# A change to a kernel

A Trainium2 kernel in raw Bass. Each change is traced through the code before it is run; then its result is given, and at the end why.

## The inputs

From the reference program:

~~~python
kernel_name = 'mk_prb_d1_jaxref_r4_40b166'
_drawn_inputs = setup_inputs
def setup_inputs(seed: int=0):
    np.random.seed(seed)
    _w = jnp.asarray
    def _L0_attn_setup():
        import jax, jax.numpy as jnp
        import numpy as np
        import math
        FACTOR = 1
        key = jax.random.key(seed)
        x = jax.random.normal(key, (8, 128, 1024), dtype=jnp.float32)
        return {'x': x}
    _L0_attn_in = _L0_attn_setup()
    def _L0_ffn_setup():
        import jax, jax.numpy as jnp
        import numpy as np
        _TRIPLES = [(1, 2, 3), (1, 4, 5), (1, 7, 6), (2, 4, 6), (2, 5, 7), (3, 4, 7), (3, 6, 5)]
        def _oct_struct():
            S = np.zeros((8, 8, 8), np.float32)
            S[0, 0, 0] = 1.0
            for i in range(1, 8):
                S[0, i, i] = 1.0
                S[i, 0, i] = 1.0
                S[i, i, 0] = -1.0
            for a, b, c in _TRIPLES:
                for x, y, z in ((a, b, c), (b, c, a), (c, a, b)):
                    S[x, y, z] = 1.0
                    S[y, x, z] = -1.0
            return jnp.asarray(S)
        S_OCT = _oct_struct()
        N_EMBD = 1024
        HIDDEN = 2732
        def ternary_dequant(W):
            scale = jnp.mean(jnp.abs(W))
            Wq = scale * jnp.clip(jnp.round(W / scale), -1.0, 1.0)
            return W + jax.lax.stop_gradient(Wq - W)
        def oct_ternary_linear(xp, W):
            Wq = ternary_dequant(W)
            M = jnp.einsum('jik,jod->koid', S_OCT, Wq)
            return jnp.einsum('...id,koid->...ko', xp, M)
        key = jax.random.key(seed)
        k1, k2, k3, k4 = jax.random.split(key, 4)
        B, T = (2, 512)
        d8, h8 = (N_EMBD // 8, HIDDEN // 8)
        std_in = 1.0 / np.sqrt(N_EMBD)
        std_h = 1.0 / np.sqrt(HIDDEN)
        return {'x': jax.random.normal(k1, (B, T, N_EMBD), jnp.float32), 'w_gate': jax.random.normal(k2, (8, h8, d8), jnp.float32) * std_in, 'w_up': jax.random.normal(k3, (8, h8, d8), jnp.float32) * std_in, 'w_down': jax.random.normal(k4, (8, d8, h8), jnp.float32) * std_h}
    _L0_ffn_in = _L0_ffn_setup()
    _d = {'L0_attn_x': _L0_attn_in['x'], 'L0_ffn_w_gate': _L0_ffn_in['w_gate'], 'L0_ffn_w_up': _L0_ffn_in['w_up'], 'L0_ffn_w_down': _L0_ffn_in['w_down']}
    _x0 = _d['L0_attn_x']
    _d['L0_attn_x'] = jax.random.normal(jax.random.fold_in(jax.random.key(seed), 1), (1, 2048, 1024), dtype=_x0.dtype)
    del _x0
    return _d
def setup_inputs(seed=0):
    import zlib
    import numpy as np
    out = dict(_drawn_inputs(seed))
    spreads = {}
    factors = {}
    for name, (base, spread) in spreads.items():
        noise = np.random.default_rng([zlib.crc32(name.encode()), seed]).standard_normal(out[name].shape)
        drawn = base * np.exp(spread * noise) if base else spread * noise
        out[name] = jnp.asarray(drawn.astype(out[name].dtype))
    for name, factor in factors.items():
        out[name] = (out[name] * factor).astype(out[name].dtype)
    return out
~~~

## The kernel

This version passes the check below. Parts that the changes do not touch are left out, as marked.

~~~python
def octonion_ffn_attention_kernel(nc, x, w_gate, w_up, w_down, dft, lag, out):
    import concourse.bass as bass
    from concourse import mybir
    from contextlib import ExitStack
    F32, F16, I32 = mybir.dt.float32, mybir.dt.float16, mybir.dt.int32
    ALU, ACT, AX = mybir.AluOpType, mybir.ActivationFunctionType, mybir.AxisListType
    P = 128
    ROWS, D = x.shape
    NJ, HB, DB = w_gate.shape
    NC = 3
    CH = -(-HB // NC)
    WIDE = tuple(len(range(c, HB, NC)) for c in range(NC))
    T = 256
    NT = T // P
    G = ROWS // T
# ... lines 16 to 18 left out
    XS = 512.0
    HS = 2.0 ** -7
# ... lines 21 to 23 left out
    NL = lag.shape[2]
    NQ = dft.shape[1]
# ... lines 26 to 32 left out
                     ((0, 0, 15), (0, 11, 8), (1, 1, 9), (1, 10, 14), (2, 4, 13), (2, 15, 10), (3, 5, 11), (3, 14, 12)))
    DOWN_TERMS = (((0, 20, 2), (0, 23, 7), (1, 16, 1), (1, 17, 5), (2, 18, 3), (2, 21, 4), (3, 19, 6), (3, 22, 0)),
                  ((0, 21, 2), (0, 24, 4), (1, 19, 0), (1, 20, 7), (2, 22, 5), (2, 23, 1), (3, 18, 6), (3, 25, 3)))
# ... lines 36 to 45 stand in the diff
            units += [("G", g, c, 0)]
            if c == 1 or c == 2 and g < G - 1:
                units += [("N", g - 1, c - 1)]
            units += [("U", g, c, 0)]
            if c and g < G - 1:
                units += [("X", g + 1, c - 1)]
            units += [("G", g, c, 1), ("U", g, c, 1)]
            if c == 2 and g < G - 1:
                units += [("F", g + 1)]
# ... lines 55 to 64 stand in the diff
    halves, free_after = {}, {(G - 1, NC - 1): [("U", G - 2, NC - 1, 1)]}
    spare = [(i, None) for i in range(8)]
    for u in units:
# ... lines 68 to 74 left out
    sum_at, var_at, rstd_at, norm_at, dot_at = {}, {}, {}, {}, {}
    for g in range(2, G):
        a, b = g - 2, g - 1
        sum_at[place["F", b]], sum_at[place["G", b, 0, 0]] = (g, 0), (g, 1)
# ... lines 79 to 94 stand in the diff
    for _, g, t in n_no:
        z_at[place["N", g, t] + (t if g == G - 1 else 1 if t == 0 else 2 if g == G - 2 else 3)] = (g, t)
    bound_at = place["N", G - 1, 1]
    ctx = ExitStack()
    with ctx:
        def sb(name, shape, dt):
            return ctx.enter_context(nc.sbuf_tensor(name, shape, dt))
        def sem(name):
# ... lines 103 to 109 stand in the diff
        hs = sb("hs", [CH, 8, T], F32)
        pk = sb("pk", [P, 2, 2, T], F32)
        bd = sb("bd", [P, 2, 2, T], F32)
# ... lines 113 to 117 left out
        pw = sb("pw", [P, NQ, T], F16)
        dft_sb = sb("dft_sb", [P, NQ, NQ * P], F16)
        lag_sb = sb("lag_sb", [P, NQ, NL], F16)
        ident = sb("ident", [P, P], F32)
        ones = sb("ones", [P, P], F32)
        few = sb("few", [P, 24], F32)
# ... lines 124 to 129 stand in the diff
        r0 = sb("r0", [P, NT], F32)
        rr = sb("rr", [P, NT], F32)
        rs = sb("rs", [P, NTILE], F32)
# ... lines 133 to 140 left out
        stage = [raw[:, 7168:7168 + NJ * NC * DB], raw[:, 10240:10240 + NJ * NC * DB], raw[:, 13312:13312 + NJ * HB]]
        up_stage = [stage[m].rearrange("p (j c d) -> p j c d", j=NJ, c=NC) for m in range(2)]
        down_stage = stage[2].rearrange("p (j h) -> p j h", j=NJ)
# ... lines 144 to 150 stand in the diff
        slow_corr = slow[:, 2 * D:3 * D]
        slow_w = slow[:, 3 * D:4 * D]
# ... lines 153 to 159 left out
        acc = ctx.enter_context(nc.psum_tensor("acc", [P, 4, 2, 512], F32))
        def bank_pair(n, rows=P):
            return acc[0:rows, n % 4, :, :]
        x_in = [sem(f"x_in{t}") for t in range(NT)]; zx_in = [sem(f"zx_in{t}") for t in range(NT)]
        w_in = [sem(f"w_in{m}") for m in range(3)]; tab_in = sem("tab_in"); out_st = sem("out_st")
        const_done = sem("const_done"); pchain = sem("pchain"); zeroed = sem("zeroed"); row_zero = sem("row_zero"); padded = sem("padded"); table_in = sem("table_in")
        abs_done = [sem(f"abs_done{m}") for m in range(3)]
        total_mm = sem("total_mm"); total_read = sem("total_read"); thr_done = [sem(f"thr_done{m}") for m in range(3)]
        wt_mm = sem("wt_mm"); sign_done = sem("sign_done"); tern_done = sem("tern_done"); pairs_done = sem("pairs_done")
# ... lines 169 to 175 stand in the diff
        newton = sem("newton"); ln_done = sem("ln_done"); norm_done = sem("norm_done"); dot_done = sem("dot_done")
        power_done = sem("power_done"); bound_done = sem("bound_done"); z_done = sem("z_done"); tail_mult = sem("tail_mult"); tail_high = sem("tail_high"); tail_odd = sem("tail_odd"); tail_pair = sem("tail_pair"); tail_sum = sem("tail_sum"); tail_ready = sem("tail_ready"); out_done = sem("out_done")
        chain = sem("chain"); flag_sum = sem("flag_sum"); flag_done = sem("flag_done"); dve_tick = sem("dve_tick")
        s_sem = {n: sem("slow_" + n) for n in ("x_in", "ex_in", "dve", "act", "st", "ob")}
        s_lag = sem("slow_lag"); s_add = sem("slow_add")
# ... lines 181 to 183 left out
        def operand(g, c, t, form, level):
            rows = slice(0, WIDE[c])
# ... lines 186 to 200 left out
        def _(sp):
# ... lines 202 to 213 left out
            def load_x(g):
                sp.wait_ge(x_mm, x_no["X", g - 1, 1] + 1)
                sp.wait_ge(dot_done, NT * g)
                for t in range(NT):
                    sp.dma_start(xr[:, t, :], x_rows[NT * g + t, :, :]).then_inc(x_in[t], 16)
# ... lines 219 to 225 stand in the diff
                for t in range(NT):
                    k = NT * g + t
                    sp.wait_ge(out_done, k + 1)
                    sp.dma_start(out_rows[k, :, :], zx[:, t, :]).then_inc(out_st, 16)
# ... lines 230 to 237 left out
        def _(pe):
# ... lines 239 to 257 left out
            def gate_up(n, u, which):
                kind, g, c, Y = u
                wm = wg if kind == "G" else wu
                first = True
                if which == 0:
                    seen = set()
                    for i, (s, slot, form) in enumerate(UP_SPECTRAL[Y]):
                        for level in range(2):
                            last = nc.tensor.matmul(acc[:, n % 4, s // 2, T * (s % 2):T * (s % 2 + 1)], wm[:, c, slot, :],
                                                    xop[:, g % 2, form, level, :], start=s // 2 not in seen, stop=i % 4 == 3 and level == 1)
                            seen.add(s // 2)
                    last.then_inc(spec_mm, 1)
                else:
                    for i, (s, slot, form) in enumerate(UP_TERMS[Y]):
                        for level in range(2):
# ... lines 273 to 278 stand in the diff
                seen = set()
                for c in chunks:
                    if which == 0:
                        pe.wait_ge(h_ready, min(u_no["U", g, c, 1] + 1, LAST))
                        if u_no["U", g, c, 1] == LAST:
                            pe.wait_ge(tail_ready, t + 1)
                    for Y in range(2):
                        for i, (s, slot, form) in enumerate(table[Y]):
                            for level in range(2):
                                at = T * (s % 2) + P * Y
                                last = nc.tensor.matmul(acc[:, n % 4, s // 2, at:at + P], operand(g, c, t, form, level),
# ... lines 290 to 294 left out
            for n in range(N + 2):
                if n < N:
                    u = units[n]
                    kind = u[0]
                    owners = [units[i] for i in range(n - 4, -1, -4) if units[i][0] != "-"]
# ... lines 300 to 317 stand in the diff
                            down(n, u, 0, (0, 1))
                            pe.wait_ge(tail_ready, NT)
                            down(n + 1, units[n + 1], 0, (0,))
# ... lines 321 to 323 left out
                    elif kind == "X":
                        pe.wait_ge(norm_done, NT * u[1] + NT)
                        for i in range(4):
                            for t in range(NT):
                                j = 2 * i + u[2]
                                last = nc.tensor.transpose(acc[:, n % 4, i // 2, T * (i % 2) + P * t:T * (i % 2) + P * (t + 1)],
# ... lines 330 to 342 left out
                    elif kind == "T":
                        _, m, c = u
                        if c == 0:
                            pe.wait_ge(w_in[m], 64 if m < 2 else 16)
                        for j in range(NJ):
                            if m < 2:
                                src, rows, cols = up_stage[m][0:WIDE[c], j, c, :], P, WIDE[c]
                            else:
                                src, rows, cols = down_stage[:, j, c:c + NC * (WIDE[c] - 1) + 1:NC], WIDE[c], DB
                            last = nc.tensor.transpose(acc[0:rows, n % 4, j // 4, P * (j % 4):P * (j % 4) + cols], src,
                                                       ident[0:src.shape[0], 0:src.shape[0]])
                        last.then_inc(wt_mm, 1)
# ... lines 355 to 378 stand in the diff
                if lo == 96:
                    act.wait_ge(row_zero, 1)
                act.dma_start(stage[0][lo:hi, :].rearrange("p (j e) -> p j e", j=NJ),
                              w_gate[:, NC * lo:NC * hi, :].rearrange("j (p c) d -> p j (c d)", c=NC)).then_inc(w_in[0], 16)
# ... lines 383 to 387 left out
            def row_sum(g, t):
                k = NT * g + t
                act.wait_ge(x_in[t], 16 * (g + 1))
                if k:
                    act.wait_ge(sum_done, k)
                if g:
                    act.wait_ge(var_done, NT * g)
                nc.scalar.activation(junk[:, :], xr[:, t, :], ACT.Copy, accum_out=sm[:, k:k + 1]).then_inc(sum_done, 1)
                if t == NT - 1:
                    act.wait_ge(sum_done, k + 1)
                    nc.scalar.activation(nm[:, NT * g:NT * g + NT], sm[:, NT * g:NT * g + NT], ACT.Copy, scale=-1.0 / D).then_inc(mean_done, 1)
            def row_var(g, t):
                k = NT * g + t
                act.wait_ge(mean_done, g + 1)
                act.wait_ge(sum_done, NT * g + NT)
                if k:
                    act.wait_ge(var_done, k)
                nc.scalar.activation(junk[:, :], xr[:, t, :], ACT.Square, bias=nm[:, k:k + 1], accum_out=vr[:, k:k + 1]).then_inc(var_done, 1)
# ... lines 406 to 409 left out
            def absolute(m):
# ... lines 411 to 418 left out
                else:
                    act.wait_ge(abs_done[1], 1)
                    nc.scalar.activation(abs_junk[:, 0:NJ * HB], stage[2], ACT.Abs, accum_out=asum[:, 2, 0:1]).then_inc(abs_done[2], 1)
            def signs(n, u):
                _, m, c = u
                k = t_no[u]
                rows, cols = (P, WIDE[c]) if m < 2 else (WIDE[c], DB)
# ... lines 426 to 433 stand in the diff
                                         ACT.Sign, bias=thr[0:rows, m:m + 1]).then_inc(sign_done, 1)
            def eights(u):
# ... lines 436 to 450 stand in the diff
                    normalise(norm_at[n], 1)
                if n in z_at:
# ... lines 453 to 456 left out
                if n in round_at:
                    u = round_at[n]
                    _, g, c, Y = u
# ... lines 460 to 466 left out
                    nc.scalar.activation(half_of(g, c, NJ + 4 * Y, 0), by_tile(sums), ACT.Copy).then_inc(hhs_done if m < LAST else tail_high, 1)
                if 3 <= n < N + 3 and units[n - 3][0] == "U":
                    u = units[n - 3]
# ... lines 470 to 475 stand in the diff
                        act.wait_ge(tail_pair, 2)
                        h = last_h
                    for v in free_after[g, c]:
                        act.wait_ge(term_mm, prod_no[v] + 1)
                    nc.scalar.activation(half_of(g, c, 4 * Y, 0), by_tile(h), ACT.Copy).then_inc(hhi_done, 1)
# ... lines 481 to 484 left out
                if n < N:
                    u = units[n]
                    kind = u[0]
                    if u == ("T", 0, 0):
                        row_sum(0, 0)
                        row_sum(0, 1)
                        row_var(0, 0)
# ... lines 492 to 498 stand in the diff
                        pair = bank_pair(n)
                        if kind == "X":
                            act.wait_ge(x_mm, x_no[u] + 1)
                            nc.scalar.activation(pk[:, q % 2, :, :], pair[:, :, T:2 * T], ACT.Copy, scale=XS).then_inc(copied, 1)
# ... lines 503 to 509 stand in the diff
                        act.wait_ge(dft_mm, f_no[u] + 1)
# ... lines 511 to 548 stand in the diff
            act.wait_ge(flag_done, 1)
            rows_left = act.value_load(flag[0:1, 0:1])
# ... lines 551 to 563 left out
        def _(dve):
            count = [0]
            def link(ins):
                count[0] += 1
                ins.then_inc(chain, 1)
                dve.wait_ge(chain, count[0])
# ... lines 570 to 574 left out
            def thresholds(n, m):
                dve.wait_ge(total_mm, m + 1)
                nc.vector.tensor_reduce(tot[:, m:m + 1], acc[:, n % 4, 0, 0:2], AX.X, ALU.add).then_inc(total_read, 1)
                dve.wait_ge(total_read, m + 1)
                nc.vector.tensor_scalar_mul(thr[:, m:m + 1], tot[:, m:m + 1], 0.5 / N_W).then_inc(thr_done[m], 1)
                dve.wait_ge(thr_done[m], 1)
# ... lines 581 to 606 stand in the diff
                nc.vector.tensor_tensor(s[:, 0:3:2, :, :], two[:, :, 0, :, :], two[:, :, 1, :, :], ALU.add)
                nc.vector.tensor_tensor(s[:, 1:4:2, :, :], two[:, :, 0, :, :], two[:, :, 1, :, :], ALU.subtract).then_inc(pairs_done, 1)
                dve.wait_ge(pairs_done, k + 1)
                for op, (a, alu) in enumerate(((0, ALU.add), (0, ALU.subtract), (1, ALU.add), (1, ALU.subtract))):
                    if m < 2:
                        dst = (wg, wu)[m][:, c, 4 * op:4 * op + 4, 0:cols].rearrange("p (b v) d -> p b v d", b=2)
                    else:
                        dst = wd[0:rows, 4 * op:4 * op + 4, c, :].rearrange("p (b v) d -> p b v d", b=2)
                    last = nc.vector.tensor_tensor(dst, s[:, a:a + 1, :, :].broadcast_to([rows, 2, 2, cols]), s[:, 2:4, :, :], alu)
                last.then_inc(slots_done, 1)
            def dot(g, t):
                k = NT * g + t
                dve.wait_ge(norm_done, NT * g + NT)
                if k:
                    dve.wait_ge(dot_done, k)
                nc.vector.scalar_tensor_tensor(dj[:, :], xr[:, t, 0:D // 2], 1.0, xr[:, t, D // 2:D], ALU.mult, ALU.mult,
                                               accum_out=dots[:, k:k + 1]).then_inc(dot_done, 1)
# ... lines 624 to 641 left out
            def first_adds(n, u):
                kind, q = u[0], quad_no[u]
                (p0, p1, p2, _), (o1, o3), (b, d) = quad_parts(n, u)
                if kind == "X" and u[2] == 1:
                    b, d = d, b
                dve.wait_ge(copied, q + 1)
                if q >= 2:
                    dve.wait_ge(y_done, 4 * q - 4)
                if kind == "X":
                    nc.vector.scalar_tensor_tensor(b, p2, XS, o3, ALU.mult, ALU.add).then_inc(l1_done, 1)
                    dve.wait_ge(xlo_done, x_no[u] + 1)
                    nc.vector.scalar_tensor_tensor(p1, p0, XS, o1, ALU.mult, ALU.subtract).then_inc(l1_done, 1)
                    nc.vector.scalar_tensor_tensor(d, p2, XS, o3, ALU.mult, ALU.subtract).then_inc(l1_done, 1)
                    dve.wait_ge(l1_done, 4 * q + 2)
                    nc.vector.scalar_tensor_tensor(p0, p0, XS, o1, ALU.mult, ALU.add).then_inc(l1_done, 1)
                else:
                    nc.vector.tensor_tensor(b, p2, o3, ALU.add).then_inc(l1_done, 1)
                    nc.vector.tensor_tensor(p1, p0, o1, ALU.subtract).then_inc(l1_done, 1)
                    nc.vector.tensor_tensor(d, p2, o3, ALU.subtract).then_inc(l1_done, 1)
                    dve.wait_ge(l1_done, 4 * q + 2)
                    nc.vector.tensor_tensor(p0, p0, o1, ALU.add).then_inc(l1_done, 1)
# ... lines 663 to 728 left out
            for n in range(N + 2):
                u = units[n] if n < N else ("",)
                kind = u[0]
                if kind == "X":
                    four = bank_pair(n).rearrange("p b (i t) -> p (b i) t", t=T)
                    at = 4 * u[2]
                    dve.wait_ge(xhi_done, x_no[u] + 1)
                    nc.vector.scalar_tensor_tensor(xop[:, u[1] % 2, at:at + 4, 1, :], four, XS, xop[:, u[1] % 2, at:at + 4, 0, :], ALU.mult, ALU.subtract).then_inc(xlo_done, 1)
                if u == ("T", 0, 0):
                    dve.wait_ge(w_in[0], 64)
                    half = NJ * NC * DB // 2
                    nc.vector.tensor_reduce(asum[0:CH, 0, 0:1], stage[0][0:CH, 0:half], AX.X, ALU.add, apply_absolute_value=True).then_inc(abs_done[0], 1)
                    dve.wait_ge(ln_done, 1)
                    nc.vector.tensor_scalar(xr[:, 1, :], xr[:, 1, :], nm[:, 1:2], rs[:, 1:2], ALU.add, ALU.mult).then_inc(norm_done, 1)
# ... lines 743 to 764 stand in the diff
                        most = D - DB
                        dve.wait_ge(term_mm, prod_no[v] + 1)
                        dve.wait_ge(z_done, n_no[v] + 1)
                        nc.vector.scalar_tensor_tensor(res[:, 0:most], pair[:, 0:most], osc[:, :], res[:, 0:most], ALU.mult, ALU.add)
                        nc.vector.scalar_tensor_tensor(res[:, most:D], pair[:, most:D], nosc[:, :], res[:, most:D], ALU.mult, ALU.add).then_inc(out_done, 1)
                    elif v[0] == "F":
# ... lines 771 to 798 stand in the diff
            rows_left = dve.value_load(flag[0:1, 0:1])
            with dve.If(rows_left > 0):
# ... lines 801 to 853 left out
        def _(pool):
# ... lines 855 to 864 left out
            def rstd(g):
# ... lines 866 to 879 left out
                nc.gpsimd.tensor_tensor(rs[:, two], r0[:, :], rr[:, :], ALU.mult).then_inc(newton, 1)
                pool.wait_ge(newton, 6 * g + 6)
# ... lines 882 to 887 stand in the diff
                _, g, c, Y = u
                if m in rstd_at:
                    rstd(rstd_at[m])
                h = hx[0:CH, m % 4, :, :]
                pool.wait_ge(h_done, m + 1)
# ... lines 893 to 911 left out
    L, P = 1024, 128
# ... lines 913 to 935 left out
~~~

## The check

Each version is built for the chip and then run in the instruction-level simulator with its race detector on. The run must end, and the outputs must be finite and agree with the reference within bounds. A version can fail by a data race, a semaphore race, a deadlock, NaN or inf, wrong values, a read of memory that it has not written, or a refusal by the build. The simulator fills memory that was never written with NaN and refuses most reads of bytes that still belong to an earlier tile.

## Change 1, to the kernel above

~~~diff
--- before.py
+++ after.py
@@ -36,10 +36,18 @@
     UP_EIGHTS = ((16, 0, 1, 1), (17, 1, 3, -1), (20, 4, 2, 1), (22, 6, 2, -1))
     DOWN_EIGHTS = ((16, 0, 4, 1), (20, 4, 2, -1), (22, 6, 2, 1), (24, 0, 2, -1))
     NS, NSD = 24, 26
-    units = [("T", 0, 0), ("S", 0), ("X", 0, 0), ("X", 0, 1), ("T", 1, 0), ("S", 1)]
-    units += [("G", 0, 0, 0), ("G", 0, 0, 1), ("U", 0, 0, 0), ("U", 0, 0, 1), ("T", 0, 1), ("T", 1, 1), ("F", 0)]
-    units += [("G", 0, 1, 0), ("U", 0, 1, 0), ("G", 0, 1, 1), ("U", 0, 1, 1), ("T", 0, 2), ("T", 1, 2)]
-    units += [("X", 1, 0), ("S", 2), ("X", 1, 1)]
+    DIRECTS = 2
+    product = {(0, i): (i, 1) for i in range(NJ)}
+    product.update({(i, 0): (i, 1) for i in range(NJ)})
+    product.update({(i, i): (0, -1) for i in range(1, NJ)})
+    for a, b, c in ((1, 2, 3), (1, 4, 5), (1, 7, 6), (2, 4, 6), (2, 5, 7), (3, 4, 7), (3, 6, 5)):
+        for i, j, k in ((a, b, c), (b, c, a), (c, a, b)):
+            product[i, j], product[j, i] = (k, 1), (k, -1)
+    DIRECT = [sorted(((k // 2, j, 4 * (i % 2) + i // 2 + (NJ if (sign < 0) != (k == 6) else 0)) for (j, i), (k, sign) in product.items() if k % 2 == Y),
+                     key=lambda e: (e[2] // 8, e[2] // 4, e[0])) for Y in range(2)]
+    units = [("T", 0, 0), ("S", 0), ("X", 0, 0), ("X", 0, 1), ("G", 0, 0, 0), ("G", 0, 0, 1), ("T", 1, 0), ("S", 1)]
+    units += [("U", 0, 0, 0), ("F", 0), ("T", 0, 1), ("U", 0, 0, 1), ("T", 1, 1), ("G", 0, 1, 0), ("X", 1, 0), ("G", 0, 1, 1), ("X", 1, 1)]
+    units += [("U", 0, 1, 0), ("T", 0, 2), ("T", 1, 2), ("U", 0, 1, 1), ("S", 2)]
     units += [("G", 0, 2, 0), ("U", 0, 2, 0), ("G", 0, 2, 1), ("U", 0, 2, 1), ("F", 1), ("T", 2, 0), ("T", 2, 1), ("T", 2, 2)]
     for g in range(1, G):
         for c in range(NC):
@@ -55,10 +63,14 @@
     units += [("N", G - 2, 1)] + [("-", i) for i in range(4)] + [("N", G - 1, 0), ("N", G - 1, 1), ("-", 4), ("R",)]
     N = len(units)
     place = {u: n for n, u in enumerate(units)}
-    def rank(kinds):
-        return {u: i for i, u in enumerate(u for u in units if u[0] in kinds)}
+    def is_direct(u):
+        return u[0] in "GU" and u[1] == 0 and u[2] < DIRECTS or u[0] == "T" and u[1] < 2 and u[2] < DIRECTS
+    def rank(kinds, direct=(False, True)):
+        return {u: i for i, u in enumerate(u for u in units if u[0] in kinds and is_direct(u) in direct)}
     prod_no = rank("GUN")
-    quad_no = rank("GUNX")
+    sums_no = rank("GUN", (False,))
+    quad_no = rank("GUNX", (False,))
+    late_no, eights_no = rank("T", (True,)), rank("T", (False,))
     x_no, f_no, t_no, s_no = rank("X"), rank("F"), rank("T"), rank("S")
     g_no, u_no, n_no = rank("G"), rank("U"), rank("N")
     LAST = len(u_no) - 1
@@ -79,16 +91,24 @@
         var_at[place["U", b, 0, 0]], var_at[place["G", b, 0, 1]] = (g, 0), (g, 1)
         rstd_at[u_no["U", b, 0, 0]] = g
         norm_at[place["N", b - 1, 0]] = g
-    dot_at[place["T", 1, 0]], dot_at[place["S", 1]] = (0, 0), (0, 1)
-    sum_at[place["U", 0, 0, 1]], sum_at[place["T", 0, 1]] = (1, 0), (1, 1)
-    var_at[place["T", 1, 1]], var_at[place["F", 0]] = (1, 0), (1, 1)
-    rstd_at[2] = 1
-    norm_at[place["U", 0, 1, 1]] = 1
-    dot_at[place["X", 1, 0]], dot_at[place["S", 2]] = (1, 0), (1, 1)
+    sum_at[place["U", 0, 0, 0]] = var_at[place["U", 0, 0, 0]] = (1, None)
+    rstd_at[0] = 1
+    norm_at[place["U", 0, 0, 1]] = 1
+    slots_at = {place[at]: t for at, t in ((("U", 0, 0, 0), ("T", 0, 0)), (("U", 0, 0, 1), ("T", 1, 0)), (("G", 0, 1, 0), ("T", 0, 1)),
+                                           (("G", 0, 1, 1), ("T", 1, 1)), (("T", 1, 2), ("T", 0, 2)), (("U", 0, 1, 1), ("T", 1, 2)))}
+    eights_at = {place[at]: t for at, t in ((("T", 1, 1), ("T", 0, 0)), (("G", 0, 1, 0), ("T", 1, 0)), (("U", 0, 1, 0), ("T", 0, 1)),
+                                            (("S", 2), ("T", 0, 2)), (("G", 0, 2, 0), ("T", 1, 2)), (("F", 1), ("T", 1, 1)))}
+    silu_at, product_at = {}, {}
+    lags_at = {place[u] + (2 if u[1] else 1): u for u in f_no}
+    x_sums = {place[u] + (3 if u[1] == 0 else 1): u for u in x_no}
+    for u in g_no:
+        silu_at[place[u] + (3 if u == ("G", 0, 0, 1) else 2)] = u
+    for u in u_no:
+        product_at[place[u] + (1 if is_direct(u) else 2)] = u
     round_at, z_at = {}, {}
     for u in u_no:
         _, g, c, Y = u
-        late = 6 if g == 0 or c == 2 else 4 if (c, Y, g) == (1, 0, G - 1) else 5
+        late = 4 + (c == 1 and Y == 1) if is_direct(u) else 6 if g == 0 or c == 2 else 4 if (c, Y, g) == (1, 0, G - 1) else 5
         if (g, c) == (G - 1, NC - 1):
             late = 4 + 3 * (1 - Y)
         round_at[place[u] + late] = u
@@ -103,7 +123,8 @@
             return ctx.enter_context(nc.semaphore(name))
         wg = sb("wg", [P, NC, NS, P], F16)
         wu = sb("wu", [P, NC, NS, P], F16)
-        wd = sb("wd", [CH, NSD, NC, DB], F16)
+        wd = sb("wd", [P, NSD, NC, DB], F16)
+        nx = wd[:, :, :, :].rearrange("p s c d -> p (s c d)")[:, 0:2 * NJ * T].rearrange("p (f l t) -> p f l t", f=NJ, l=2)
         xop = sb("xop", [P, 2, 2 * NJ, 2, T], F16)
         hop = sb("hop", [P, 8, 2 * NJ, 2, P], F16)
         hx = sb("hx", [P, 4, 4, T], F32)
@@ -124,6 +145,7 @@
         asum = few[:, 0:6].rearrange("p (m i) -> p m i", i=2)
         tot, thr = few[:, 6:9], few[:, 9:12]
         gsc, ngsc, hsc, nhsc, osc, nosc, fs = [few[:, i:i + 1] for i in range(12, 19)]
+        gsc4, ngsc4, hsc4, nhsc4 = [few[:, i:i + 1] for i in range(19, 23)]
         sm = sb("sm", [P, NTILE], F32)
         nm = sb("nm", [P, NTILE], F32)
         vr = sb("vr", [P, NTILE], F32)
@@ -144,7 +166,7 @@
         small = zx[:, :, :].rearrange("p t d -> p (t d)").bitcast(F16)
         wt = [small[:, 1024 * i:1024 * (i + 1)].rearrange("p (j d) -> p j d", j=NJ) for i in range(2)]
         tt = [small[:, 2048 + 1024 * i:3072 + 1024 * i].rearrange("p (k v d) -> p k v d", k=4, v=2) for i in range(2)]
-        abs_junk = hx[:, :, :, :].rearrange("p a i t -> p (a i t)").bitcast(F16)
+        abs_junk = hop[:, 0, :, :, :].rearrange("p f l t -> p (f l t)")
         slow = raw
         slow_x = slow[:, 0:D]
         slow_out = slow[:, D:2 * D]
@@ -169,7 +191,7 @@
         slots_done = sem("slots_done"); eights_done = sem("eights_done"); scales_done = sem("scales_done")
         x_mm = sem("x_mm"); spec_mm = sem("spec_mm"); term_mm = sem("term_mm"); dft_mm = sem("dft_mm"); lag_mm = sem("lag_mm"); flag_mm = sem("flag_mm")
         copied = sem("copied"); l1_done = sem("l1_done"); y_done = sem("y_done")
-        xhi_done = sem("xhi_done"); xhs_done = sem("xhs_done"); xlo_done = sem("xlo_done"); x_ready = sem("x_ready"); fold_done = sem("fold_done")
+        xhi_done = sem("xhi_done"); nhi_done = sem("nhi_done"); nlo_done = sem("nlo_done"); late_done = sem("late_done"); xhs_done = sem("xhs_done"); xlo_done = sem("xlo_done"); x_ready = sem("x_ready"); fold_done = sem("fold_done")
         silu_done = sem("silu_done"); h_done = sem("h_done"); hhi_done = sem("hhi_done"); h_free = sem("h_free")
         hpair_done = sem("hpair_done"); hs_done = sem("hs_done"); hhs_done = sem("hhs_done"); h_ready = sem("h_ready")
         sum_done = sem("sum_done"); mean_done = sem("mean_done"); var_done = sem("var_done");
@@ -219,7 +241,7 @@
             load_x(1)
             load_x(2)
             sp.wait_ge(slots_done, len(t_no))
-            sp.wait_ge(eights_done, len(t_no))
+            sp.wait_ge(eights_done, len(eights_no))
             for t in range(NT):
                 sp.dma_start(zx[:, t, :], x_rows[t, :, :]).then_inc(zx_in[t], 16)
             for g in range(G):
@@ -273,6 +295,26 @@
                             last = nc.tensor.matmul(acc[:, n % 4, s // 2, T * (s % 2):T * (s % 2 + 1)], wm[:, c, slot, :],
                                                     xop[:, g % 2, form, level, :], start=False, stop=i % 4 == 3 and level == 1, skip_group_check=True)
                     last.then_inc(term_mm, 1)
+            def direct_unit(n, u, banks):
+                kind, g, c, Y = u
+                wm = wg if kind == "G" else wu
+                terms = [e for e in DIRECT[Y] if e[0] // 2 in banks]
+                seen = set()
+                for i, (s, j, form) in enumerate(terms):
+                    if u == ("G", 0, 0, 0):
+                        if form < NJ:
+                            pe.wait_ge(xlo_done, form // 4 + 1)
+                        else:
+                            pe.wait_ge(nhi_done, form // 4 - 1)
+                            pe.wait_ge(nlo_done, form // 4 - 1)
+                    rest = [e for e in terms[i + 1:] if e[0] // 2 == s // 2]
+                    for level in range(2):
+                        last = nc.tensor.matmul(acc[:, n % 4, s // 2, T * (s % 2):T * (s % 2 + 1)], wm[:, c, 2 * NJ + j, :],
+                                                xop[:, 0, form, level, :] if form < NJ else nx[:, form - NJ, level, :],
+                                                start=s // 2 not in seen, stop=not rest and level == 1)
+                        seen.add(s // 2)
+                if 1 in banks:
+                    last.then_inc(term_mm, 1)
             def down(n, u, which, chunks=range(NC)):
                 _, g, t = u
                 table = DOWN_SPECTRAL if which == 0 else DOWN_TERMS
@@ -300,18 +342,25 @@
                     if owners and kind != "-":
                         bank_free(owners[0])
                     if kind in "GU":
-                        if u[3] == 0 and u[1] == 0:
-                            pe.wait_ge(slots_done, t_no["T", "GU".index(kind), u[2]] + 1)
-                            pe.wait_ge(eights_done, t_no["T", "GU".index(kind), u[2]] + 1)
+                        weights = ("T", "GU".index(kind), u[2])
+                        if is_direct(u):
+                            pe.wait_ge(tern_done, 2 * t_no[weights] + 2)
+                        elif u[3] == 0 and u[1] == 0:
+                            pe.wait_ge(slots_done, t_no[weights] + 1)
+                        elif u[3] == 0 and u[1] == 1:
+                            pe.wait_ge(late_done, len(late_no))
                         if u == ("G", 0, 0, 0):
                             pe.wait_ge(padded, 2)
-                        if kind == "G" and u[2:] == (0, 0):
+                        if kind == "G" and u[1] and u[2:] == (0, 0):
                             pe.wait_ge(x_ready, 2 * u[1] + 2)
-                        gate_up(n, u, 0)
+                        if not is_direct(u):
+                            gate_up(n, u, 0)
+                        else:
+                            direct_unit(n, u, (0,) if u == ("G", 0, 0, 1) else (0, 1))
                     elif kind == "N":
                         if u == ("N", 0, 0):
                             pe.wait_ge(slots_done, len(t_no))
-                            pe.wait_ge(eights_done, len(t_no))
+                            pe.wait_ge(eights_done, len(eights_no))
                         if u[1] < G - 1:
                             down(n, u, 0)
                         elif u[2] == 0:
@@ -355,24 +404,29 @@
                     elif kind == "S":
                         pe.wait_ge(abs_done[u[1]], 2 if u[1] == 0 else 1)
                         nc.tensor.matmul(acc[:, n % 4, 0, 0:2], ones[:, :], asum[:, u[1], :], start=True, stop=True).then_inc(total_mm, 1)
+                        if u[1] == 1:
+                            direct_unit(place["G", 0, 0, 1], ("G", 0, 0, 1), (1,))
                     elif kind == "R":
                         pe.wait_ge(flag_sum, 1)
                         nc.tensor.matmul(acc[:, n % 4, 0, 0:1], ones[:, :], fs[:, :], start=True, stop=True).then_inc(flag_mm, 1)
                 if n >= 2:
                     u = units[n - 2]
-                    if u[0] in "GU":
+                    if u[0] in "GU" and not is_direct(u):
+                        if u[1] == 0 and u[3] == 0:
+                            pe.wait_ge(eights_done, eights_no["T", "GU".index(u[0]), u[2]] + 1)
                         pe.wait_ge(y_done, 4 * quad_no[u] + 4)
                         gate_up(n - 2, u, 1)
                     elif u[0] == "N":
                         pe.wait_ge(y_done, 4 * quad_no[u] + 4)
                         down(n - 2, u, 1)
-                    elif u[0] == "F":
-                        pe.wait_ge(power_done, f_no[u] + 1)
-                        for t in range(NT):
-                            for m in range(NQ):
-                                last = nc.tensor.matmul(acc[:, (n - 2) % 4, 1, NL * t:NL * (t + 1)], pw[:, m, P * t:P * (t + 1)], lag_sb[:, m, :],
-                                                        start=t == 0 and m == 0, stop=t == NT - 1 and m == NQ - 1)
-                        last.then_inc(lag_mm, 1)
+                if n in lags_at:
+                    u = lags_at[n]
+                    pe.wait_ge(power_done, f_no[u] + 1)
+                    for t in range(NT):
+                        for m in range(NQ):
+                            last = nc.tensor.matmul(acc[:, place[u] % 4, 1, NL * t:NL * (t + 1)], pw[:, m, P * t:P * (t + 1)], lag_sb[:, m, :],
+                                                    start=t == 0 and m == 0, stop=t == NT - 1 and m == NQ - 1)
+                    last.then_inc(lag_mm, 1)
         @block.scalar
         def _(act):
             for lo, hi in ((0, 96), (96, 112), (112, 113)):
@@ -426,8 +480,11 @@
                 act.wait_ge(wt_mm, k + 1)
                 act.wait_ge(thr_done[m], 1)
                 if k >= 2:
-                    act.wait_ge(pairs_done, k - 1)
-                    act.wait_ge(eights_done, k - 1)
+                    ahead = [v for v in t_no if t_no[v] == k - 2][0]
+                    act.wait_ge(tern_done, 2 * k - 2)
+                    if ahead[1] == 2:
+                        act.wait_ge(pairs_done, k - 1)
+                        act.wait_ge(eights_done, eights_no[ahead] + 1)
                 for b in range(2):
                     nc.scalar.activation(wt[k % 2][0:rows, 4 * b:4 * b + 4, 0:cols],
                                          acc[0:rows, n % 4, b, :].rearrange("p (j d) -> p j d", j=4)[:, :, 0:cols],
@@ -436,15 +493,18 @@
                 _, m, c = u
                 k = t_no[u]
                 act.wait_ge(tern_done, 2 * k + 2)
+                if m < 2:
+                    act.wait_ge(slots_done, k + 1)
+                if is_direct(u):
+                    act.wait_ge(term_mm, prod_no["GU"[m], 0, c, 1] + 1)
                 for slot, j, count, sign in UP_EIGHTS if m < 2 else DOWN_EIGHTS:
                     if m < 2:
-                        dst = (wg, wu)[m][:, c, slot:slot + count, 0:WIDE[c]]
-                        src = wt[k % 2][:, j:j + count, 0:WIDE[c]]
+                        dst = src = (wg, wu)[m][:, c, slot:slot + count, 0:WIDE[c]]
                     else:
                         dst = wd[0:WIDE[c], slot:slot + count, c, :]
                         src = wt[k % 2][0:WIDE[c], j:j + count, :]
                     last = nc.scalar.activation(dst, src, ACT.Copy, scale=8.0 * sign)
-                last.then_inc(eights_done, 1)
+                last.then_inc(late_done if is_direct(u) else eights_done, 1)
             for n in range(N + 8):
                 if n in norm_at and n < N and units[n][0] == "N":
                     normalise(norm_at[n], 0)
@@ -470,6 +530,8 @@
                     _, g, c, Y = u
                     m = u_no[u]
                     h = hx[0:CH, m % 4, :, :]
+                    if m == 0:
+                        act.wait_ge(abs_done[2], 1)
                     if m < LAST:
                         act.wait_ge(h_done, m + 1)
                     else:
@@ -492,7 +554,16 @@
                         row_var(0, 1)
                         absolute(0)
                         normalise(0, 0)
-                    if kind in "GUNX":
+                    if kind == "X" and u[1] == 0:
+                        act.wait_ge(x_mm, x_no[u] + 1)
+                        nc.scalar.activation(xop[:, 0, 4 * u[2]:4 * u[2] + 4, 0, :], bank_pair(n).rearrange("p b (i t) -> p (b i) t", t=T),
+                                             ACT.Copy, scale=XS).then_inc(xhi_done, 1)
+                    elif u == ("G", 0, 0, 0):
+                        for Y in range(2):
+                            act.wait_ge(xlo_done, Y + 1)
+                            nc.scalar.activation(pk[:, Y, :, :], bank_pair(place["X", 0, Y])[:, :, T:2 * T], ACT.Copy, scale=XS).then_inc(copied, 1)
+                            nc.scalar.activation(nx[:, 4 * Y:4 * Y + 4, 0, :], xop[:, 0, 4 * Y:4 * Y + 4, 0, :], ACT.Copy, scale=-1.0).then_inc(nhi_done, 1)
+                    elif kind in "GUNX" and not is_direct(u):
                         q = quad_no[u]
                         if q >= 2:
                             act.wait_ge(l1_done, 4 * q - 4)
@@ -503,7 +574,7 @@
                             nc.scalar.activation(xop[:, u[1] % 2, 4 * u[2]:4 * u[2] + 4, 0, :], pair.rearrange("p b (i t) -> p (b i) t", t=T),
                                                  ACT.Copy, scale=XS).then_inc(xhi_done, 1)
                         else:
-                            act.wait_ge(spec_mm, prod_no[u] + 1)
+                            act.wait_ge(spec_mm, sums_no[u] + 1)
                             rows = P if kind == "N" else CH
                             nc.scalar.activation(pk[0:rows, q % 2, :, :], pair[0:rows, :, T:2 * T], ACT.Copy).then_inc(copied, 1)
                     if kind == "F":
@@ -511,38 +582,45 @@
                         nc.scalar.activation(pw[:, :, :].rearrange("p m t -> p (m t)"), acc[:, n % 4, 0, :], ACT.Square, scale=POWER).then_inc(power_done, 1)
                     if u == ("T", 1, 0):
                         absolute(1)
-                    if u == ("G", 0, 0, 0):
+                    if u == ("F", 0):
                         absolute(2)
-                if 1 <= n <= N and units[n - 1][0] == "X":
-                    u = units[n - 1]
+                if n in x_sums:
+                    u = x_sums[n]
                     act.wait_ge(y_done, 4 * quad_no[u] + 4)
                     nc.scalar.activation(xop[:, u[1] % 2, NJ + 4 * u[2]:NJ + 4 * u[2] + 4, 0, :],
-                                         bank_pair(n - 1).rearrange("p b (i t) -> p (b i) t", t=T), ACT.Copy).then_inc(xhs_done, 1)
-                if 2 <= n < N + 2 and units[n - 2][0] == "G":
-                    u = units[n - 2]
+                                         bank_pair(place[u]).rearrange("p b (i t) -> p (b i) t", t=T), ACT.Copy).then_inc(xhs_done, 1)
+                if n in silu_at:
+                    u = silu_at[n]
                     m = g_no[u]
-                    pair = bank_pair(n - 2, CH)
+                    pair = bank_pair(place[u], CH)
+                    pos, neg = (gsc4, ngsc4) if is_direct(u) else (gsc, ngsc)
                     act.wait_ge(term_mm, prod_no[u] + 1)
                     if m >= 4:
                         act.wait_ge(h_free, m - 3)
                     if m == 0:
                         act.wait_ge(scales_done, 1)
-                        act.wait_ge(abs_done[2], 1)
                     four = pair.rearrange("p b (i t) -> p (b i) t", t=T)
                     if u[3] == 0:
-                        nc.scalar.activation(hx[0:CH, m % 4, 0:3, :], four[:, 0:3, :], ACT.Silu, scale=gsc[0:CH, :])
-                        nc.scalar.activation(hx[0:CH, m % 4, 3, :], four[:, 3, :], ACT.Silu, scale=ngsc[0:CH, :]).then_inc(silu_done, 1)
+                        nc.scalar.activation(hx[0:CH, m % 4, 0:3, :], four[:, 0:3, :], ACT.Silu, scale=pos[0:CH, :])
+                        nc.scalar.activation(hx[0:CH, m % 4, 3, :], four[:, 3, :], ACT.Silu, scale=neg[0:CH, :]).then_inc(silu_done, 1)
                     else:
-                        nc.scalar.activation(hx[0:CH, m % 4, :, :], four, ACT.Silu, scale=gsc[0:CH, :]).then_inc(silu_done, 1)
+                        nc.scalar.activation(hx[0:CH, m % 4, :, :], four, ACT.Silu, scale=pos[0:CH, :]).then_inc(silu_done, 1)
                 if 1 <= n <= N:
                     u = units[n - 1]
                     if u[0] == "T":
                         signs(n - 1, u)
-                        eights(u)
+                        if u[1] == 2:
+                            eights(u)
+                if n in eights_at:
+                    eights(eights_at[n])
                 if n in sum_at:
-                    row_sum(*sum_at[n])
+                    g, t = sum_at[n]
+                    for t in range(NT) if t is None else (t,):
+                        row_sum(g, t)
                 if n in var_at:
-                    row_var(*var_at[n])
+                    g, t = var_at[n]
+                    for t in range(NT) if t is None else (t,):
+                        row_var(g, t)
                 if n in norm_at and n < N and units[n][0] != "N":
                     normalise(norm_at[n], 0)
                     normalise(norm_at[n], 1)
@@ -581,26 +659,35 @@
             def up_scales():
                 nc.vector.tensor_scalar_mul(gsc[:, :], thr[:, 0:1], 0.5 / XS)
                 nc.vector.tensor_scalar_mul(ngsc[:, :], thr[:, 0:1], -0.5 / XS)
+                nc.vector.tensor_scalar_mul(gsc4[:, :], thr[:, 0:1], 2.0 / XS)
+                nc.vector.tensor_scalar_mul(ngsc4[:, :], thr[:, 0:1], -2.0 / XS)
                 link(nc.vector.reciprocal(hsc[:, :], thr[:, 0:1]))
-                link(nc.vector.tensor_scalar_mul(nhsc[:, :], hsc[:, :], -HS / (8.0 * XS)))
+                nc.vector.tensor_scalar_mul(nhsc[:, :], hsc[:, :], -HS / (8.0 * XS))
+                nc.vector.tensor_scalar_mul(hsc4[:, :], hsc[:, :], HS / (2.0 * XS))
+                link(nc.vector.tensor_scalar_mul(nhsc4[:, :], hsc[:, :], -HS / (2.0 * XS)))
                 nc.vector.tensor_scalar_mul(hsc[:, :], hsc[:, :], HS / (8.0 * XS)).then_inc(scales_done, 1)
                 dve.wait_ge(scales_done, 1)
             def out_scales():
                 link(nc.vector.tensor_scalar(osc[:, :], thr[:, 0:1], thr[:, 1:2], 2.0 / HS, ALU.mult, ALU.mult))
                 link(nc.vector.tensor_tensor(osc[:, :], osc[:, :], thr[:, 2:3], ALU.mult))
                 link(nc.vector.tensor_scalar_mul(nosc[:, :], osc[:, :], -1.0))
-            def weight_slots(n, u):
+            def weights_of(u):
+                _, m, c = u
+                rows, cols = (P, WIDE[c]) if m < 2 else (WIDE[c], DB)
+                return rows, cols, (wg, wu)[m][:, c, 2 * NJ:3 * NJ, 0:cols] if m < 2 else wt[t_no[u] % 2][0:rows, :, 0:cols]
+            def ternary(n, u):
                 _, m, c = u
                 k = t_no[u]
-                rows, cols = (P, WIDE[c]) if m < 2 else (WIDE[c], DB)
-                val = wt[k % 2][0:rows, :, 0:cols]
+                rows, cols, val = weights_of(u)
                 for b in range(2):
                     dve.wait_ge(sign_done, 2 * k + b + 1)
-                    if k >= 2 and b == 0:
-                        dve.wait_ge(eights_done, k - 1)
                     nc.vector.scalar_tensor_tensor(val[:, 4 * b:4 * b + 4, :],
                                                    acc[0:rows, n % 4, b, :].rearrange("p (j d) -> p j d", j=4)[:, :, 0:cols],
-                                                   thr[0:rows, m:m + 1], val[:, 4 * b:4 * b + 4, :], ALU.is_gt, ALU.min).then_inc(tern_done, 1)
+                                                   thr[0:rows, m:m + 1], wt[k % 2][0:rows, 4 * b:4 * b + 4, 0:cols], ALU.is_gt, ALU.min).then_inc(tern_done, 1)
+            def weight_slots(u):
+                _, m, c = u
+                k = t_no[u]
+                rows, cols, val = weights_of(u)
                 dve.wait_ge(tern_done, 2 * k + 2)
                 two = val.rearrange("p (b i v) d -> p b i v d", b=2, i=2)
                 s = tt[k % 2][0:rows, :, :, 0:cols]
@@ -743,22 +830,30 @@
                 if n in norm_at and kind == "N":
                     dot(norm_at[n], 0)
                     dot(norm_at[n], 1)
-                if kind and kind in "GUNX":
+                if u in quad_no and (kind != "X" or u[1]):
                     first_adds(n, u)
-                if kind == "X":
+                if kind == "X" and u[1]:
                     second_adds(n, u)
-                if n >= 2:
-                    v = units[n - 2]
+                if n in (place["G", 0, 0, 0], place["G", 0, 0, 1]):
+                    v = ("X", 0, u[3])
+                    first_adds(place[v], v)
+                    second_adds(place[v], v)
+                if n in product_at:
+                    v = product_at[n]
+                    at = place[v]
                     if v[0] == "U":
                         m = u_no[v]
                         dve.wait_ge(term_mm, prod_no[v] + 1)
                         dve.wait_ge(silu_done, m + 1)
                         if m < LAST:
-                            nc.vector.scalar_tensor_tensor(hx[0:CH, m % 4, :, :], hx[0:CH, m % 4, :, :], (hsc, nhsc)[v[3]][0:CH, :],
-                                                           bank_pair(n - 2, CH).rearrange("p b (i t) -> p (b i) t", t=T), ALU.mult, ALU.mult).then_inc(h_done, 1)
+                            scale = ((hsc4, nhsc4) if is_direct(v) else (hsc, nhsc))[v[3]]
+                            nc.vector.scalar_tensor_tensor(hx[0:CH, m % 4, :, :], hx[0:CH, m % 4, :, :], scale[0:CH, :],
+                                                           bank_pair(at, CH).rearrange("p b (i t) -> p (b i) t", t=T), ALU.mult, ALU.mult).then_inc(h_done, 1)
                         else:
                             split_last(v)
-                    elif v[0] == "N":
+                if n >= 2:
+                    v = units[n - 2]
+                    if v[0] == "N":
                         _, g, t = v
                         pair = bank_pair(n - 2).rearrange("p b e -> p (b e)")
                         res = zx[:, t, :]
@@ -771,28 +866,33 @@
                         dve.wait_ge(lag_mm, f_no[v] + 1)
                         nc.vector.tensor_reduce(dmin[:, NT * v[1]:NT * v[1] + NT], acc[:, (n - 2) % 4, 1, :].rearrange("p (t l) -> p t l", t=NT),
                                                 AX.X, ALU.min).then_inc(bound_done, 1)
-                if kind and kind in "GUN":
+                if u in sums_no:
                     second_adds(n, u)
                 if kind == "S":
                     thresholds(n, u[1])
-                    if u[1] == 0:
-                        up_scales()
                     if u[1] == 2:
                         out_scales()
                 if kind == "R":
                     dve.wait_ge(flag_mm, 1)
                     nc.vector.tensor_copy(flag[:, :], acc[:, n % 4, 0, 0:1]).then_inc(flag_done, 1)
-                if 1 <= n <= N:
+                if n in x_sums:
+                    v = x_sums[n]
+                    at = NJ + 4 * v[2]
+                    if v == ("X", 0, 1):
+                        up_scales()
+                    dve.wait_ge(xhs_done, x_no[v] + 1)
+                    nc.vector.tensor_tensor(xop[:, v[1] % 2, at:at + 4, 1, :], bank_pair(place[v]).rearrange("p b (i t) -> p (b i) t", t=T),
+                                            xop[:, v[1] % 2, at:at + 4, 0, :], ALU.subtract).then_inc(x_ready, 1)
+                    if v[2] == 1 and v[1] < 2:
+                        dot(v[1], 0)
+                        dot(v[1], 1)
+                if 1 <= n <= N and units[n - 1][0] == "T":
                     v = units[n - 1]
-                    if v[0] == "X":
-                        at = NJ + 4 * v[2]
-                        dve.wait_ge(xhs_done, x_no[v] + 1)
-                        nc.vector.tensor_tensor(xop[:, v[1] % 2, at:at + 4, 1, :], bank_pair(n - 1).rearrange("p b (i t) -> p (b i) t", t=T),
-                                                xop[:, v[1] % 2, at:at + 4, 0, :], ALU.subtract).then_inc(x_ready, 1)
-                    if v[0] == "T":
-                        weight_slots(n - 1, v)
-                if n in dot_at:
-                    dot(*dot_at[n])
+                    ternary(n - 1, v)
+                    if v[1] == 2:
+                        weight_slots(v)
+                if n in slots_at:
+                    weight_slots(slots_at[n])
                 if n == bound_at:
                     bound()
             dve.wait_ge(flag_done, 1)
@@ -882,6 +982,9 @@
                 nc.gpsimd.tensor_tensor(nmrs[:, two], nm[:, two], rs[:, two], ALU.mult)
                 nc.gpsimd.tensor_scalar_add(onep[:, two], rs[:, two], 1.0).then_inc(ln_done, 1)
             rstd(0)
+            for Y in range(2):
+                pool.wait_ge(xlo_done, Y + 1)
+                nc.gpsimd.tensor_scalar(nx[:, 4 * Y:4 * Y + 4, 1, :], xop[:, 0, 4 * Y:4 * Y + 4, 1, :], -1.0, None, ALU.mult).then_inc(nlo_done, 1)
             for u, m in u_no.items():
                 if m == LAST:
                     break
~~~

### Trace

1. Hunks in order.
 - Unit list: DIRECTS=2, the DIRECT tables, a new order of early units.
 - Ranks: is_direct, sums_no, quad_no without direct units, late_no, eights_no.
 - Schedules: slots_at, eights_at, silu_at, product_at, lags_at, x_sums, round_at.
 - Buffers: wd grows to P rows, nx aliases wd, four columns of `few`, abs_junk moves from hx to hop[:,0].
 - Semaphores: nhi_done, nlo_done, late_done; SP waits on len(eights_no).
 - PE: direct_unit, changed waits, the second bank pair half of G0001 inside S1, lag matmuls from a table.
 - ACT: signs waits, in-place eights, early X path, nhi, moved silu, sums and variances.
 - DVE: ternary split from weight_slots, more scales, delayed X adds, product_at.
 - Pool: negated low halves.

2. Numbering: T00=0, S0=1, X00=2, X01=3, G0000=4, G0001=5, T10=6, S1=7, U0000=8, F0=9, T01=10, U0001=11, T11=12, G0010=13, X10=14, G0011=15, X11=16, U0010=17, T02=18, T12=19, U0011=20, S2=21, G0020=22, U0020=23, G0021=24, U0021=25, F1=26, T20..T22=27..29, G1000=30. The PSUM slot is n%4.

3. Table arithmetic. S[j,i,k] has weight index j and input index i, and `product` maps (j,i) to (k, sign) the same way. Form `4*(i%2)+i//2` matches X, which puts j=2i+u[2] at 4*u[2]+i. The k=6 flip agrees with the negative silu scale on part 3 of Y=0. Y=1 keeps its negative product scale. The spectral gate scale is 0.5·thr/XS; the direct one is 2·thr/XS, which is four times larger, and the true dequantised weight is 2·thr times the ternary value. For the up path HS/(8XS) becomes HS/(2XS). Values agree.

4. Does G0000 read nx or xop before they exist? Y=0 contains (i,i)->(0,-1), with odd i in forms 12 to 15. It therefore waits `nhi_done` 2 and `nlo_done` 2, and `xlo_done` 2 for forms 4 to 7. ACT makes nhi at n=4 after `xlo_done`; Pool makes nlo after rstd(0). DVE makes xlo at n=2 and 3 with no wait on either. No cycle, and later direct units follow on the same PE queue.

5. PSUM groups. Each bank has one start, on the first s of that bank; the other 256-column half finds its bits clear and overwrites. The Trainium skill's PSUM page allows this for disjoint columns of one bank. `rest` puts the stop on the last term per bank. G0001 writes its bank 0 at n=5 and its bank 1 at n=7, both in slot 1; T10 uses slot 2 and S1 slot 3. Only the second call increments term_mm, so the count is 2 in prod_no order. Later increments come at 8, 11, 13, 15, 17, 20, then 24, still in that order.

6. Can the X delay deadlock? ACT n=4 copies both pairs, copied=2. DVE n=4 and 5 run quads 0 and 1. ACT n=5 waits y_done 4, ACT n=6 y_done 8. DVE n=5 waits xhs_done 1; DVE n=6 runs up_scales first, then waits xhs_done 2. ACT's silu at n=6 waits scales_done after having issued xhs. This closes. X10 and X11 become quads 2 and 3 and G0020 quad 4, in issue order.

7. Group 1 data. dot(0,*) at DVE n=6 frees load_x(1). ACT n=8 runs both sums, then both variances. Pool runs `rstd_at[0]` before its h_done wait, so ln_done arrives, and ACT normalises at n=11. X10 at PE n=14 waits norm_done 4. dot(1,*) at DVE n=17 frees load_x(2), needed at n=26.

8. Slot ownership. U0000 needs silu of G0000 (ACT 6); F0 needs silu of G0001 (ACT 8); T11 needs the product of U0000 (DVE 9); G0010 needs the bound reduction of F0 (DVE 11). That reduction waits for lag_mm from PE n=10, whose power_done comes at ACT n=9. T01 at n=10 needs T10's bank read, ending with ternary at DVE n=7. G0011 needs DVE 12, U0010 needs ACT 15, T12 needs ACT 17, U0011 needs x_ready 4 at DVE 17, S2 needs DVE 18. All are earlier. The body of bank_free is left out, so the exact counter is unseen.

9. Weights. Ternary puts values in slots 16 to 23. weight_slots writes 0 to 15 and reads 16 to 23. UP_EIGHTS has slot=16+j throughout, so the in-place scaling covers each slot once. Order of slots is T00 at 8, T10 at 11, T01 at 13, T11 at 15, T02 at 19, T12 at 20: k order, so slots_done k+1 is exact. Eights run at 12, 13, 17, 26 for late_done and at 21, 22, 28, 29, 30 for eights_done; the direct ones wait slots_done and term_mm of the last Y=1 reader. T10 at 13 waits for term_mm 4 from PE 11.

10. Who orders group 1 reads? Each u[3]==0 unit waits `late_done` 4, the last from ACT n=26, against PE n=30. ACT had waited slots_done before each, so slots 0 to 15 are covered too. G0020 waits slots_done 5; its terms at PE n=24 wait eights_done 1. That some spectral slot is 16 or above is the question: the table is left out, and the changed waits treat it as below 16.

11. G0020 dropped its x_ready wait and reads sum forms 8 to 15. PE reused X01's slot at n=7, and DVE reads that slot until x_ready 2, so a correct bank release orders it.

12. wt reuse: signs waits tern_done 2k-2, the end of the read by k-2 for m<2, where nothing else reads wt now. For k=8 it waits pairs_done 7 and eights_done 3, right for T20. SP loads zx after slots_done 9 and eights_done 5; late eights touch only wg and wu.

13. nx against wd: nx needs 2·8·256=4096 elements of 9984. The last reader is U0011. DVE waits its term_mm at n=21 and first writes wd at n=28. ACT has waited a later term_mm by n=24 and writes wd at 28. nlo and nhi are ordered through PE's waits. PE reads all 128 rows, which the new shape has.

14. abs_junk in hop[:,0] has 4096 elements against 2728 or 3072 wanted. absolute(2) runs at ACT n=9; the first hop rounding is at n=11 and waits `abs_done[2]`. hx therefore needs no guard in silu.

15. Round times 12, 15, 21, 25, 29, 31 keep m order, each after its hhi at 11, 14, 20, 23, 26, 28. silu_at and product_at have no repeated keys. spec_mm is now incremented only by spectral units and ACT waits sums_no+1.

16. Scales: gsc4 to nhsc4 are columns 19 to 22 of 24. nhsc and hsc4 precede the linked nhsc4 on one VectorE FIFO, so the in-place hsc write follows all reads; scales_done follows every scale. Pool's tensor_scalar touches only SBUF, as the skill's PSUM page demands of GpSimd.

17. Weighing: no printed wait lacks its producer, counts match issue order, and scales agree. What remains unseen includes bank_free, the spectral table, the allocations of junk and dj, and the padding writes. The riskiest new access is the in-place eights on wg and wu while direct matmuls read them; `act.wait_ge(term_mm, prod_no["GU"[m], 0, c, 1] + 1)` closes it. The forecast is a pass.

Verdict before the run: it passes the check (chance of passing: 80 in 100).

### Result

The version passed the check. It also gave the right result on a Trainium2 chip.

## Why change 1 passed

A near version deadlocked:

~~~text
DeadlockException: Deadlock detected!
simulate(): machine quiescent with 49 timeline(s) still parked — deadlock:
  core 0 I-11164: parked on SemWait { wait: SyncWait { sync_type: semaphore, id: 149, ant_name: Some("hhi_done"), wait_mode: sem_ge_imm, wait_value: Some(1), wait_reg: None }, receive_overhead_ns: 35 }
  core 0 I-549: parked on SemWait { wait: SyncWait { sync_type: semaphore, id: 125, ant_name: Some("tern_done"), wait_mode: sem_ge_imm, wait_value: Some(6), wait_reg: None }, receive_overhead_ns: 29 }
~~~

From that version to this one:

~~~diff
--- before.py
+++ after.py
@@ -97,5 +97,5 @@
     slots_at = {place[at]: t for at, t in ((("U", 0, 0, 0), ("T", 0, 0)), (("U", 0, 0, 1), ("T", 1, 0)), (("G", 0, 1, 0), ("T", 0, 1)),
                                            (("G", 0, 1, 1), ("T", 1, 1)), (("T", 1, 2), ("T", 0, 2)), (("U", 0, 1, 1), ("T", 1, 2)))}
-    eights_at = {place[at]: t for at, t in ((("T", 0, 1), ("T", 0, 0)), (("G", 0, 1, 0), ("T", 1, 0)), (("U", 0, 1, 0), ("T", 0, 1)),
+    eights_at = {place[at]: t for at, t in ((("T", 1, 1), ("T", 0, 0)), (("G", 0, 1, 0), ("T", 1, 0)), (("U", 0, 1, 0), ("T", 0, 1)),
                                             (("S", 2), ("T", 0, 2)), (("G", 0, 2, 0), ("T", 1, 2)), (("F", 1), ("T", 1, 1)))}
     silu_at, product_at = {}, {}
@@ -583,5 +583,5 @@
                     if u == ("T", 1, 0):
                         absolute(1)
-                    if u == ("T", 1, 1):
+                    if u == ("F", 0):
                         absolute(2)
                 if n in x_sums:
~~~

The easiest place to break is the scalar queue waiting on its own later work. `abs_junk` now lies in `hop[:, 0, ...]`, so the first half written into `hop` must follow `absolute(2)`, and `if m == 0: act.wait_ge(abs_done[2], 1)` orders that. The wait stands at n=11, three units after `("U", 0, 0, 0)` at 8.

`abs_done[2]` is incremented only inside `absolute(2)`, on the same in-order ACT program. It must therefore come earlier in that program, and `if u == ("F", 0): absolute(2)` puts it at n=9.

The near version called it under `("T", 1, 1)`, at n=12. ACT would stop at n=11 on its own later increment. `hhi_done` is incremented only after that wait, so it never reached 1, as the message shows. The signs of `("T", 0, 1)` also come later in ACT's n=11 pass, so that unit's ternary step lacks `sign_done` and `tern_done` cannot reach 6: the message's other wait. Which engine owns each parked instruction is not printed.

The `eights_at` edit is likely incidental. At n=10 its waits, `tern_done` 2, `slots_done` 1 and `term_mm` 2, have producers that do not depend on the blocked step; that edit alone is not run. The rule comes from the code's program order.

The trace in hindsight. The forecast was right. Step 14 decided it: it places `absolute(2)` at ACT n=9 and its wait at n=11. Step 11 is false in one detail: `G0020` had no `x_ready` wait to drop. The old condition `kind == "G" and u[2:] == (0, 0)` put group 0's wait on `G0000`, and the change drops it there; the ordering through the release of X01's bank that the step gives does not depend on this detail. Step 17 names the in-place eights as the riskiest access, while the near version broke at the wait of step 14. Steps 8, 10, 11 and 17 rest partly on left-out lines: the body of `bank_free`, the spectral table, the allocations of `junk` and `dj`, and the padding writes. The simulator pass and the right result on the chip show no failure from these in the runs made; they do not show each ordering separately.

To carry over. When scratch memory moves and its guard wait moves with it, within the engine that also raises the semaphore, number that engine's loop trips and check that the increment is issued in an earlier place than the wait.
